# A change to a kernel

A Trainium2 kernel in Tile for eight cores. Each change is traced through the code before it is run; then its result is given, and at the end why.

## The inputs

From the reference program:

~~~python
kernel_name = 'mk_conv_seq_d2_conv_nchw256_95fe4f'
~~~

The reference program's inputs, by name, type and shape, before any split over the cores:

~~~text
x: bfloat16 [4, 256, 64, 64]
L0_conv_Wq: bfloat16 [32, 256]
L0_conv_bq: bfloat16 [32]
L0_conv_Wk: bfloat16 [32, 256]
L0_conv_bk: bfloat16 [32]
L0_conv_Wv: bfloat16 [256, 256]
L0_conv_bv: bfloat16 [256]
L0_conv_gamma: bfloat16 [1]
L1_conv_theta_w: bfloat16 [32, 256]
L1_conv_theta_b: bfloat16 [32]
L1_conv_phi_w: bfloat16 [32, 256]
L1_conv_phi_b: bfloat16 [32]
L1_conv_g_w: bfloat16 [128, 256]
L1_conv_g_b: bfloat16 [128]
L1_conv_out_w: bfloat16 [256, 128]
L1_conv_out_b: bfloat16 [256]
L1_conv_gamma: bfloat16 [1]
~~~

## The kernel

This version passes the check below. Lines that stand in the diff are not repeated here, as marked.

~~~python
import concourse.bass as bass
import concourse.mybir as mybir
from concourse.masks import make_identity
from concourse.libnrt import (
    PhysicalAddress,
    get_dma_mask_from_physical,
    logical_to_physical_core_id,
)
from concourse.kernels.custom_comms.operand import DstId, remote_transfer
BF = mybir.dt.bfloat16
FH = mybir.dt.float16
F32 = mybir.dt.float32
AF = mybir.ActivationFunctionType
ALU = mybir.AluOpType
AX = mybir.AxisListType
NT = 4096
HT = 1024
NB = 4
SUB0 = 512
KEYS1 = 1024
def input_shard_spec():
    return {}
def _phys(arm, rank):
    lg = arm.logical - arm.logical % 8 + rank
    return logical_to_physical_core_id(lg, arm.node_id_4, trn_type="TRN2")
def _send(tcc, arm, moves, sem):
    me = _phys(arm, arm.logical % 8)
    parts = []
    for i, (rank_to, dst, src) in enumerate(moves):
        to = _phys(arm, rank_to)
        pa = PhysicalAddress.from_phys(to)
        parts.append(remote_transfer(
            dst_ids=[DstId(rid=pa.rid, pnc=pa.pnc)],
            dma_engine_mask=get_dma_mask_from_physical(me, to) & _share(i, len(moves)),
            remote_sem=sem.sem,
            src=src,
            dst=dst,
        ))
    tcc.remote_dma_fused(parts)
def _share(i, n):
    return sum(1 << e for e in range(16) if e % n == i)
def _nsem(arm, rank_from, rank_to, i=0, n=1):
    mask = get_dma_mask_from_physical(_phys(arm, rank_from), _phys(arm, rank_to)) & _share(i, n)
    return bin(mask).count("1")
def kernel(tc, ins, outs):
    nc = tc.nc
    out = outs[0]
    pe, act, dve, pool, sp = nc.tensor, nc.scalar, nc.vector, nc.gpsimd, nc.sync
    PE, POOL, SP = mybir.EngineType.PE, mybir.EngineType.Pool, mybir.EngineType.SP
    pid = sp.partition_id()
    gcol = pid // 4 * 4
    tok0 = pid % 4 * 1024
    tok1 = (pid + 2) % 4 * 1024
    x_d = ins["x"].rearrange("b (k p) h w -> p (b k) (h w)", p=128)
# ... lines 55 to 66 stand in the diff
        xt = [cp.tile([128, 2, 512], BF, name=f"xt{c}") for c in range(6)]
        def load_x(c):
            m, t0 = [(0, tok0), (0, tok0), (0, tok1), (0, tok1), (1, tok0), (1, tok0)][c]
            sp.dma_start(out=xt[c][:], in_=x_d[:, bass.ds(gcol + m * 2, 2), bass.ds(t0 + (c % 2) * 512, 512)])
        def xsl(m, c):
            return xt[c + 4 * m]
# ... lines 73 to 86 stand in the diff
        act.dma_start(out=wv[:], in_=ins["L0_conv_Wv"][:, :].rearrange("(t p) c -> p t c", p=128))
        warm = cp.tile([128, 1], F32, name="warm")
        dve.memset(warm[:], 0.0)
        act.activation(warm[:], warm[:], AF.Exp)
        for c in range(1, 6):
            load_x(c)
        w2b = cp.tile([64, 256], BF, name="w2b")
        sp.dma_start(out=w2b[0:32, :], in_=ins["L1_conv_theta_w"][:, :])
        sp.dma_start(out=w2b[32:64, :], in_=ins["L1_conv_phi_w"][:, :])
        gw = cp.tile([128, 256], BF, name="gw")
        sp.dma_start(out=gw[:], in_=ins["L1_conv_g_w"][:, :])
        ow = cp.tile([128, 2, 128], BF, name="ow")
        sp.dma_start(out=ow[:], in_=ins["L1_conv_out_w"][:, :].rearrange("(t p) c -> p t c", p=128))
        bvo = cp.tile([128, 5], BF, name="bvo")
        sp.dma_start(out=bvo[:, 0:2], in_=ins["L0_conv_bv"][:].rearrange("(k p) -> p k", p=128))
        gm = cp.tile([128, 2], BF, name="gm")
        sp.dma_start(out=gm[:, 0:1], in_=ins["L0_conv_gamma"][:].unsqueeze(0).to_broadcast([128, 1]))
        sp.dma_start(out=gm[:, 1:2], in_=ins["L1_conv_gamma"][:].unsqueeze(0).to_broadcast([128, 1]))
# ... lines 105 to 111 stand in the diff
            return qv[m][it // 4][lo:lo + 64, o:o + 128].bitcast(FH)
        def v_(m, it):
            o = 256 + (it % 4) * 257
            return qv[m][it // 4][:, o:o + 257]
        kt = cp.tile([128, 2 * HT], FH, name="kt")
        mz = cp.tile([128, 16, 128], FH, name="mz")
        mz1 = cp.tile([128, 16, 128], FH, name="mz1")
        x1 = cp.tile([128, 2, 2 * HT], BF, name="x1")
# ... lines 120 to 127 stand in the diff
        owT = cp.tile([128, 256], BF, name="owT")
        gmf = cp.tile([128, 2], F32, name="gmf")
# ... lines 130 to 193 stand in the diff
                it = e * 2 + h
                for k in range(2):
                    pe.matmul(p[:, h * 256:(h + 1) * 256], lhsT=xsl(m, c)[:, k, it * 128:(it + 1) * 128],
                              rhs=wvT[:, k, :], start=(h == 0 and k == 0), stop=(h == 1 and k == 1),
                              skip_group_check=True)
            dst = qv[m][c][:, 256 + e * 514:256 + (e + 1) * 514].rearrange("p (t c) -> p t c", t=2)[:, :, 0:256]
            src = p[:].rearrange("p (t c) -> p t c", t=2)
            if eng is act:
                act.activation(dst, src, AF.Copy)
            else:
# ... lines 204 to 233 stand in the diff
            for arm in tc.SwitchCoreId([POOL], n=256):
                me = arm.logical % 8
                if send:
                    _send(tcc, arm, [(me ^ d, tiles[2 + 3 * c + d - 1][:], tiles[c][:]) for d in (1, 2, 3)], sem)
                if wait:
                    tcc.wait_inc(sem, sum(_nsem(arm, me ^ d, me, d - 1, 3) for d in (1, 2, 3)),
                                 acquire=[tiles[2 + 3 * c + d - 1][:] for d in (1, 2, 3)])
        def xqv(m, c, **kw):
            exchange(qv[m], c, tcc.sems[2 + c], **kw)
        def mate(c, wait):
            for arm in tc.SwitchCoreId([POOL], n=256):
                me = arm.logical % 8
                if not wait:
                    _send(tcc, arm, [(me ^ 1, qv[0][4 + c][:], qv[0][c][:])], tcc.sems[c // 2])
                else:
                    tcc.wait_inc(tcc.sems[c // 2], 2 * _nsem(arm, me ^ 1, me),
                                 acquire=[qv[0][4 + i][:] for i in (c - 1, c)])
# ... lines 251 to 288 stand in the diff
            e1 = wk.tile([128, 257], F32, name="e1")
            act.activation(e0[:], acc[0][:, 0:257], AF.Copy)
            dve.tensor_copy(e1[:], acc[1][:, 0:257])
            return e0, e1
        def ev0b(o, j, e):
            es_ = wk.tile([128, 257], F32, name="es")
            dve.tensor_tensor(es_[:], e[0][:], e[1][:], ALU.add)
            rr = wk.tile([128, 1], F32, name="rr")
            dve.reciprocal(rr[:], es_[:, 256:257])
            dve.tensor_scalar(o[:, j, :], es_[:, 0:256], rr[:], gmf[:, 0:1], ALU.mult, ALU.mult)
# ... lines 299 to 337 stand in the diff
        def av1(m, b, u):
# ... lines 339 to 345 stand in the diff
                    for j in range(2):
# ... lines 347 to 354 stand in the diff
            acc = acc1.pop((m, b))
            o = wk.tile([128, 2, 128], BF, name="o1")
            rr = wk.tile([128, 2], F32, name="rr1")
            e0 = wk.tile([128, 2, 129], F32, name="f0")
            es_ = wk.tile([128, 2, 129], F32, name="fs")
            act.activation(e0[:], acc[0][:, 0:258].rearrange("p (a b) -> p a b", a=2), AF.Copy)
            dve.tensor_tensor(es_[:], acc[1][:, 0:258].rearrange("p (a b) -> p a b", a=2), e0[:], ALU.add)
            dve.reciprocal(rr[:], es_[:, :, 128:129].rearrange("p a b -> p (a b)"))
            for q in range(2):
                dve.tensor_scalar(o[:, q, :], es_[:, q, 0:128], rr[:, q:q + 1], gmf[:, 1:2], ALU.mult, ALU.mult)
# ... lines 365 to 402 stand in the diff
                    if kind == 0:
                        lhsT = q_(m, 4 * s + 2 * u + r)
                        src = kt
                    else:
# ... lines 407 to 428 stand in the diff
        A, B = 0, 1
        items = [(0, A, b, s) for b in range(4) for s in range(8)]
        items += [(0, B, b, s) for b in (0, 1) for s in range(8)]
        items += [(1, A, 0, 0), (1, A, 0, 1)]
# ... lines 433 to 491 stand in the diff
            if kind == 0 and s == 7:
                held = []
                def mid():
                    for j in range(2):
                        av0(m, b, s, acc, j)
                        if j == 0:
                            held.append(ev0a(acc[0]))
                S(nxt, mid)
                for f, a in extra[i]:
                    f(*a)
                o = wk.tile([128, 2, 256], BF, name="o")
                held.append(ev0a(acc[1]))
                for j in range(2):
# ... lines 505 to 512 stand in the diff
                for j in range(2):
                    av0(m, b, s, acc, j)
            else:
# ... lines 516 to 521 stand in the diff
~~~

## The check

Each version is built for the chip and then run in the instruction-level simulator with its race detector on. The run must end, and the outputs must be finite and agree with the reference within bounds. A version can fail by a data race, a semaphore race, a deadlock, NaN or inf, wrong values, a read of memory that it has not written, or a refusal by the build. The simulator fills memory that was never written with NaN and refuses most reads of bytes that still belong to an earlier tile. Tile gives a tile its slot at its first write; tiles of one tag take their slots in the order in which the code first writes them, while other ready work may be reordered; a deadlock over slots is found when the kernel is built. The race detector takes semaphore waits and drains, with what follows from them, as order. Queue order serves between TensorE's matmuls and transposes, except in the row-tile case below; on another engine it does not order a compute instruction's write after an earlier compute instruction's read, whatever the distance. It also counts as data races, when nothing orders them, two engines on one PSUM bank and 32-partition quadrant, reads included; two matmuls from different row tiles of one tiling mode into one bank and quadrant; and two Pool instructions in which different Q7 cores both read or both write the same 16 partitions, the cores being counted from each operand's start partition. A wait on an engine's compute instruction covers its earlier compute instructions. Most reads of SBUF or PSUM bytes last written under another tensor's name are refused, padding included.

## Change 1, to the kernel above

~~~diff
--- before.py
+++ after.py
@@ -55,12 +55,12 @@
     import contextlib
     with contextlib.ExitStack() as es:
         cp = es.enter_context(tc.sbuf_pool(name="const", bufs=1))
-        ps_s = es.enter_context(tc.psum_pool(name="ps_s", bufs=4))
+        ps_s = es.enter_context(tc.psum_pool(name="ps_s", bufs=2))
         ps_a = es.enter_context(tc.psum_pool(name="ps_a", bufs=4))
-        pp = es.enter_context(tc.sbuf_pool(name="pp", bufs=4))
+        pp = es.enter_context(tc.sbuf_pool(name="pp", bufs=6))
         wk = es.enter_context(tc.sbuf_pool(name="wk", bufs=2))
-        def sbank(dt=F32):
-            return ps_s.tile([128, 512 if dt == F32 else 1024], dt, name="s")
+        def spair():
+            return ps_s.tile([128, 2, 512], F32, name="s")
         w2 = cp.tile([64, 256], BF, name="w2")
         act.dma_start(out=w2[0:32, :], in_=ins["L0_conv_Wq"][:, :])
         act.dma_start(out=w2[32:64, :], in_=ins["L0_conv_Wk"][:, :])
@@ -73,14 +73,16 @@
         load_x(0)
         b4 = cp.tile([128, 4], BF, name="b4")
         dve.memset(b4[:], 0.0)
-        for col in (0, 3):
-            for r0 in (32, 96):
-                dve.memset(b4[r0:r0 + 1, col:col + 1], 1.0)
-        def load_b(eng, col, n):
-            for r0 in (0, 64):
+        sc = cp.tile([128, 1], BF, name="sc")
+        dve.memset(sc[:], 0.0)
+        for r0 in (0, 64):
+            dve.memset(b4[r0 + 32:r0 + 33, 0:1], 1.0)
+            dve.memset(sc[r0:r0 + 32, :], 1.0)
+        def load_b(eng, col, n, off=0):
+            for r0 in (off, off + 64):
                 eng.dma_start(out=b4[r0:r0 + 32, col:col + 1], in_=ins[n][:].unsqueeze(1))
         load_b(pool, 0, "L0_conv_bq")
-        load_b(act, 1, "L0_conv_bk")
+        load_b(act, 1, "L0_conv_bk", 32)
         ident = cp.tile([128, 128], BF, name="ident")
         make_identity(nc, ident[:])
         wv = cp.tile([128, 2, 256], BF, name="wv")
@@ -105,7 +107,7 @@
         sp.dma_start(out=bvo[:, 2:4], in_=ins["L1_conv_out_b"][:].rearrange("(k p) -> p k", p=128))
         sp.dma_start(out=bvo[:, 4:5], in_=ins["L1_conv_g_b"][:].unsqueeze(1))
         load_b(sp, 2, "L1_conv_theta_b")
-        load_b(sp, 3, "L1_conv_phi_b")
+        load_b(sp, 3, "L1_conv_phi_b", 32)
         qv = [[cp.tile([128, 256 + 4 * 257], BF, name=f"qv{m}{c}") for c in range(8)] for m in range(2)]
         def q_(m, it):
             lo, o = 64 * (it % 2), (it % 4) // 2 * 128
@@ -120,8 +122,8 @@
         tht = cp.tile([128, 2 * HT], FH, name="tht")
         kv = [[cp.tile([128, 128 + 129], BF, name=f"kv{m}{i}") for i in range(8)] for m in range(2)]
         recv = [[cp.tile([128, 8, 512], BF, name=f"recv{m}{i}") for i in range(4)] for m in range(2)]
-        wz = cp.tile([128, 2, 2, 128], BF, name="wz")
-        wz1 = cp.tile([128, 2, 2, 128], BF, name="wz1")
+        wz = cp.tile([128, 2, 128], BF, name="wz")
+        wz1 = cp.tile([128, 2, 128], BF, name="wz1")
         identh = cp.tile([128, 128], FH, name="identh")
         wvT = cp.tile([128, 2, 256], BF, name="wvT")
         gwT = cp.tile([128, 2, 128], BF, name="gwT")
@@ -130,64 +132,65 @@
         gb = cp.tile([128, 4], F32, name="gb")
         zz = cp.tile([128, 512], BF, name="zz")
         dve.memset(zz[:], 0.0)
-        dve.memset(wz[:], 0.0)
+        dve.memset(kt[:], 0.0)
         dve.memset(mz[:, 0:4, :], 0.0)
         for m, c in [(0, 0), (0, 1), (0, 2), (0, 3), (1, 0), (1, 1)]:
             dve.memset(qv[m][c][:, 256:256 + 4 * 257].rearrange("p (t c) -> p t c", t=4)[:, :, 256:257], 1.0)
         dve.tensor_copy(identh[:], ident[:])
-        pool.memset(wz1[:], 0.0)
         pool.memset(mz[:, 4:16, :], 0.0)
         for i in range(4):
             pool.memset(kv[i // 2][i % 2][:, 256:257], 1.0)
+            pool.memset(kv[i // 2][i % 2][:, 0:128], 0.0)
+            for r0 in (32, 96):
+                pool.memset(kv[i // 2][i % 2][r0:r0 + 1, 0:128].bitcast(FH), 1.0)
         pool.memset(mz1[:], 0.0)
         es.enter_context(tc.manual_schedule(engines={PE, mybir.EngineType.Activation, mybir.EngineType.DVE}))
         tcc = es.enter_context(tc.collective(
             replica_groups=[list(range(8))],
             shared_outs=[t[:] for l in (qv[0][2:], qv[1][2:], kv[0][2:], kv[1][2:], recv[0], recv[1]) for t in l],
-            sems=16,
+            sems=24,
         ))
+        def half_tile(ap, blk, j):
+            return ap[:, blk * 256:(blk + 1) * 256].rearrange("p (h j t) -> p j h t", h=2, j=2)[:, j]
         def abank():
             return ps_a.tile([128, 512], F32, name="a")
         def tr_w(w, z):
-            p = sbank(BF)
+            p = spair()
+            pb = p[:, 0, :].bitcast(BF)
             for k in range(2):
-                pe.transpose(p[:, k * 64:(k + 1) * 64], w[:, k * 128:(k + 1) * 128], ident[0:64, 0:64])
-            pv = p[:, 0:128].rearrange("p (k g m) -> p k g m", k=2, g=2)
-            dve.tensor_copy(z[:, :, :, 0:32], pv)
-            act.activation(z[:, :, :, 64:96], pv, AF.Copy)
+                pe.transpose(pb[:, k * 64:(k + 1) * 64], w[:, k * 128:(k + 1) * 128], ident[0:64, 0:64])
+            pv = pb[:, 0:128].rearrange("p (k m) -> p k m", k=2)
+            dve.tensor_copy(z[:, :, 0:64], pv)
+            act.activation(z[:, :, 64:128], pv, AF.Copy)
         pw = abank()
         for _ in range(9):
             pe.matmul(pw[:], lhsT=zz[:, 0:128], rhs=zz[:], start=True, stop=True)
         tr_w(w2, wz)
         def tr_v():
-            p = sbank(BF)
+            p = spair()
+            pb = p[:, 0, :].bitcast(BF)
             for k in range(2):
                 for t in range(2):
                     o = (k * 2 + t) * 128
-                    pe.transpose(p[:, o:o + 128], wv[:, t, k * 128:(k + 1) * 128], ident[:])
-            dve.tensor_copy(wvT[:], p[:, 0:512].rearrange("p (k m) -> p k m", k=2))
-        def proj(w, g, xs):
-            p = sbank()
+                    pe.transpose(pb[:, o:o + 128], wv[:, t, k * 128:(k + 1) * 128], ident[:])
+            dve.tensor_copy(wvT[:], pb[:, 0:512].rearrange("p (k m) -> p k m", k=2))
+        def qkproj(m, c, withk=True):
+            p = spair()
             for k in range(2):
-                pe.matmul(p[:], lhsT=w[:, k, g, :], rhs=xs(k), start=(k == 0), stop=(k == 1))
-            return p
-        def x1s(m, c):
-            o = m * HT + c * 512
-            return lambda k: x1[:, k, o:o + 512]
-        def qproj(m, c, eng=None):
-            p = proj(wz, 0, lambda k: xsl(m, c)[:, k, :])
+                pe.matmul(p[:, 0, :], lhsT=wz[:, k, :], rhs=xsl(m, c)[:, k, :], start=(k == 0), stop=(k == 1))
             for r in range(2):
                 lo = slice(64 * r, 64 * r + 64)
                 dst = qv[m][c][lo, 0:256].bitcast(FH).rearrange("p (u t) -> p u t", u=2)
-                src = p[lo, :].rearrange("p (u r t) -> p r u t", u=2, r=2)[:, r]
-                if eng is act or (eng is None and r):
-                    act.activation(dst, src, AF.Identity, bias=b4[lo, 0:1])
+                src = p[lo, 0, :].rearrange("p (u r t) -> p r u t", u=2, r=2)[:, r]
+                if r:
+                    act.activation(dst, src, AF.Identity, bias=b4[lo, 0:1], scale=sc[lo, :])
                 else:
-                    dve.tensor_scalar(dst, src, b4[lo, 0:1], None, ALU.add)
-        def kproj(m, c):
-            p = proj(wz, 1, lambda k: xsl(m, c)[:, k, :])
-            o = m * HT + c * 512
-            act.activation(kt[:, o:o + 512], p[:], AF.Identity, bias=b4[:, 1:2])
+                    dve.tensor_scalar(dst, src, sc[lo, :], b4[lo, 0:1], ALU.mult, ALU.add)
+            if withk:
+                o = m * HT + c * 512
+                for r in range(2):
+                    a, b_ = slice(64 * r, 64 * r + 32), slice(64 * r + 32, 64 * r + 64)
+                    act.activation(kt[a, o:o + 512], p[b_, 0, :], AF.Identity, bias=b4[b_, 1:2])
         def vproj(m, c, e, eng, pool_):
             p = pool_()
             for h in range(2):
@@ -204,30 +207,33 @@
                 dve.tensor_copy(dst, src)
         def maxpass(lhs, rhs, t0, mzt):
             n = sum(r[1] for r in rhs)
-            p = [sbank(), sbank()]
+            p = spair()
             for i, (rt, w) in enumerate(rhs):
                 for r in range(2):
                     s0 = 64 * r
-                    pe.matmul(p[r][:, i * w:(i + 1) * w], lhsT=lhs[s0:s0 + 64, (t0 + r) * 128:(t0 + r + 1) * 128],
+                    pe.matmul(p[:, r, i * w:(i + 1) * w], lhsT=half_tile(lhs[s0:s0 + 64, :], t0 // 2, r),
                               rhs=rt[s0:s0 + 64, :], start=(i == 0), stop=(i == len(rhs) - 1), skip_group_check=True)
-            for r in range(2):
-                m = wk.tile([128, 1], F32, name="m")
-                dve.tensor_reduce(m[:], p[r][:, 0:n], AX.X, ALU.max, negate=True)
-                dve.tensor_copy(mzt[:, t0 + r, :].rearrange("p (a b) -> p a b", a=2)[:, :, 32:33],
-                                m[:].unsqueeze(1).to_broadcast([128, 2, 1]))
+            m = wk.tile([128, 2], F32, name="m")
+            dve.tensor_reduce(m[:], p[:, :, 0:n], AX.X, ALU.max, negate=True)
+            dve.tensor_copy(mzt[:, t0:t0 + 2, :].rearrange("p t (a b) -> p t a b", a=2)[:, :, :, 32],
+                            m[:].unsqueeze(2).to_broadcast([128, 2, 2]))
         def mrow(t0, n, mzt, target):
-            p = sbank()
+            p = spair()
             for t in range(n):
-                pe.matmul(p[:, t * 128:(t + 1) * 128], lhsT=mzt[:, t0 + t, :], rhs=identh[:],
-                          start=(t == 0), stop=(t == n - 1), skip_group_check=True)
-            sl = target[:, t0 * 128:(t0 + n) * 128]
-            dve.tensor_tensor(sl, sl, p[:, 0:n * 128], ALU.add)
+                for h in range(2):
+                    lo = slice(64 * h, 64 * h + 64)
+                    pe.matmul(p[:, h, t * 64:(t + 1) * 64], lhsT=mzt[lo, t0 + t, :], rhs=identh[lo, lo],
+                              start=(t == 0), stop=(t == n - 1), skip_group_check=True)
+            for i in range(n // 2):
+                o = t0 * 128 + i * 256
+                sl = target[:, o:o + 256].rearrange("p (h c) -> p h c", h=2)
+                dve.tensor_tensor(sl, sl, p[:, :, i * 128:(i + 1) * 128], ALU.add)
         def mp0(m, b):
             maxpass(kt, [(qv[m][0][:, 0:256].bitcast(FH), 256)], m * 8 + 2 * b, mz)
         def mr0(m, b):
             mrow(m * 8 + 2 * b, 2, mz, kt)
-        def mp1(m, t):
-            maxpass(tht, [(kv[m][i][:, 0:128].bitcast(FH), 128) for i in (0, 2)], m * 8 + t, mz1)
+        def mp1(m, b):
+            maxpass(tht, [(kv[m][i][:, 0:128].bitcast(FH), 128) for i in (0, 2)], m * 8 + 2 * b, mz1)
         def mr1(m, c):
             mrow(m * 8 + 4 * c, 4, mz1, tht)
         def exchange(tiles, c, sem, send=True, wait=True):
@@ -251,38 +257,36 @@
         def vp(m, c):
             vproj(m, c, 0, act, abank)
             vproj(m, c, 1, dve, abank)
-        qproj(0, 0)
-        kproj(0, 0)
+        qkproj(0, 0)
         tr_v()
         mp0(0, 0)
         vp(0, 0)
         mate(0, False)
-        qproj(0, 1)
+        qkproj(0, 1)
         mr0(0, 0)
         vp(0, 1)
         mate(1, False)
         for c in (2, 3):
-            qproj(0, c)
+            qkproj(0, c, False)
             vp(0, c)
             mate(c, False)
         for c in (1, 3):
             mate(c, True)
         for c in (0, 1):
-            qproj(1, c)
+            qkproj(1, c)
             vp(1, c)
         for c in (0, 1):
             xqv(1, c)
-        spair = {}
+        pts = {}
         def av0(m, b, s, acc, j):
-            pt = spair[0, m, b, s]
+            pt = pts[0, m, b, s]
             for r in range(2):
                 for u in range(2):
                     it = 4 * s + 2 * u + r
                     for h in range(2):
                         first = s == 0 and r == 0 and u == 0
                         last = s == 7 and r == 1 and u == 1
-                        o = u * 256 + j * 128
-                        pe.matmul(acc[j][h][:, 0:257], lhsT=pt[64 * h:64 * h + 64, r, o:o + 128],
+                        pe.matmul(acc[j][h][:, 0:257], lhsT=half_tile(pt[64 * h:64 * h + 64, r, :], u, j),
                                   rhs=v_(m, it)[64 * h:64 * h + 64, :], start=first, stop=last)
         def ev0a(acc):
             e0 = wk.tile([128, 257], F32, name="e0")
@@ -299,39 +303,48 @@
         outs0 = {}
         def tr0(m, b):
             o = outs0.pop((m, b))
-            p = sbank(BF)
+            p = spair()
             for c in range(2):
                 for j in range(2):
-                    pe.transpose(p[:, c * 256 + j * 128:c * 256 + (j + 1) * 128], o[:, j, c * 128:(c + 1) * 128], ident[:])
+                    q = (c * 2 + j) * 64
+                    for h in range(2):
+                        lo = slice(64 * h, 64 * h + 64)
+                        pe.matmul(p[:, h, q:q + 64], lhsT=o[lo, j, c * 128:(c + 1) * 128], rhs=ident[lo, lo],
+                                  start=(q == 0), stop=(q == 192), skip_group_check=True)
             o0 = m * HT + b * 256
             for c in range(2):
-                dve.scalar_tensor_tensor(x1[:, c, o0:o0 + 256], p[:, c * 256:(c + 1) * 256], gb[:, c:c + 1],
-                                         xsl(m, b // 2)[:, c, (b % 2) * 256:(b % 2 + 1) * 256], ALU.add, ALU.add)
-        def pool4(p):
-            m = wk.tile([128, 128], F32, name="pm")
-            dve.tensor_reduce(m[:].rearrange("p (h w) -> p h w", h=4),
-                              p[:].rearrange("p (h a w b) -> p h w a b", h=4, a=2, w=32), AX.XY, ALU.max)
-            return m
-        def p_phi(m, c):
-            t = pool4(proj(wz1, 1, x1s(m, c)))
-            dve.tensor_scalar(kv[m][c][:, 0:128].bitcast(FH), t[:], b4[:, 3:4], None, ALU.add)
+                dve.scalar_tensor_tensor(
+                    x1[:, c, o0:o0 + 256].rearrange("p (h t) -> p h t", h=2),
+                    p[:, :, c * 128:(c + 1) * 128], gb[:, c:c + 1],
+                    xsl(m, b // 2)[:, c, (b % 2) * 256:(b % 2 + 1) * 256].rearrange("p (h t) -> p h t", h=2),
+                    ALU.add, ALU.add)
         gqs = {}
-        def p_g(m, c):
-            p = sbank()
+        def proj1(m, b):
+            c, e = divmod(b, 2)
+            o = m * HT + b * 256
+            p = spair()
             for k in range(2):
-                pe.matmul(p[:], lhsT=gwT[:, k, :], rhs=x1s(m, c)(k), start=(k == 0), stop=(k == 1))
-            mg = pool4(p)
-            gq = wk.tile([128, 128], BF, name="gq")
-            dve.tensor_scalar(gq[:], mg[:], bvo[:, 4:5], None, ALU.add)
-            gqs[m, c] = gq
-        def p_th(m, c):
-            p = proj(wz1, 0, x1s(m, c))
-            o = m * HT + c * 512
-            act.activation(tht[:, o:o + 512], p[:], AF.Identity, bias=b4[:, 2:3])
+                pe.matmul(p[:, 0, 0:256], lhsT=wz1[:, k, :], rhs=x1[:, k, o:o + 256], start=(k == 0), stop=(k == 1))
+            for k in range(2):
+                pe.matmul(p[:, 1, 0:256], lhsT=gwT[:, k, :], rhs=x1[:, k, o:o + 256], start=(k == 0), stop=(k == 1))
+            if e == 0:
+                gqs[m, c] = wk.tile([128, 128], BF, name="gq")
+            mx = wk.tile([128, 2, 64], F32, name="mx")
+            for i in range(2):
+                dve.tensor_reduce(mx[:, i, :].rearrange("p (h w) -> p h w", h=2),
+                                  p[:, i, 0:256].rearrange("p (h a w b) -> p h w a b", h=2, a=2, w=32), AX.XY, ALU.max)
+            for r in range(2):
+                a, b_ = slice(64 * r, 64 * r + 32), slice(64 * r + 32, 64 * r + 64)
+                dve.tensor_scalar(kv[m][c][a, e * 64:(e + 1) * 64].bitcast(FH), mx[b_, 0, :], b4[b_, 3:4], None, ALU.add)
+            dve.tensor_scalar(gqs[m, c][:, e * 64:(e + 1) * 64], mx[:, 1, :], bvo[:, 4:5], None, ALU.add)
+            act.activation(tht[:, o:o + 256], p[:, 0, 0:256], AF.Identity, bias=b4[:, 2:3], scale=sc[:])
         def p_gt(m, c):
-            p = sbank(BF)
-            pe.transpose(p[:, 0:128], gqs.pop((m, c))[:], ident[:])
-            dve.tensor_copy(kv[m][c][:, 128:256], p[:, 0:128])
+            p = spair()
+            gq = gqs.pop((m, c))
+            for h in range(2):
+                lo = slice(64 * h, 64 * h + 64)
+                pe.matmul(p[:, h, 0:64], lhsT=gq[lo, :], rhs=ident[lo, lo], start=True, stop=True)
+            dve.tensor_copy(kv[m][c][:, 128:256].rearrange("p (h c) -> p h c", h=2), p[:, :, 0:64])
             exchange(kv[m], c, tcc.sems[4 + 2 * m + c])
         acc1 = {}
         order = [[0, 2, 3, 4], [1, 5, 6, 7]]
@@ -339,7 +352,7 @@
             if u == 0:
                 acc1[m, b] = [abank() for _ in range(2)]
             acc = acc1[m, b]
-            pt = spair.pop((1, m, b, u))
+            pt = pts.pop((1, m, b, u))
             for r in range(2):
                 for t in range(2):
                     g_ = kv[m][order[u][2 * t + r]][:, 128:257]
@@ -347,8 +360,7 @@
                         for h in range(2):
                             first = u == 0 and r == 0 and t == 0 and j == 0
                             last = u == 1 and r == 1 and t == 1 and j == 1
-                            o = t * 256 + j * 128
-                            pe.matmul(acc[h][:, j * 129:(j + 1) * 129], lhsT=pt[64 * h:64 * h + 64, r, o:o + 128],
+                            pe.matmul(acc[h][:, j * 129:(j + 1) * 129], lhsT=half_tile(pt[64 * h:64 * h + 64, r, :], t, j),
                                       rhs=g_[64 * h:64 * h + 64, :], start=first, stop=last, skip_group_check=True)
         o1s = {}
         def fin1(m, b):
@@ -365,38 +377,41 @@
             o1s[m, b] = o
         def fin2a(m, b):
             o = o1s.pop((m, b))
-            p = sbank(BF)
+            p = spair()
             for j in range(2):
-                pe.transpose(p[:, j * 128:(j + 1) * 128], o[:, j, :], ident[:])
+                for h in range(2):
+                    lo = slice(64 * h, 64 * h + 64)
+                    pe.matmul(p[:, h, j * 64:(j + 1) * 64], lhsT=o[lo, j, :], rhs=ident[lo, lo],
+                              start=(j == 0), stop=(j == 1), skip_group_check=True)
             oT = wk.tile([128, 256], BF, name="oT")
-            dve.tensor_copy(oT[:], p[:, 0:256])
+            dve.tensor_copy(oT[:].rearrange("p (h t) -> p h t", h=2), p[:, :, 0:128])
             o1s[m, b] = oT
         def fin2b(m, b):
             oT = o1s.pop((m, b))
             rv = recv[m][b]
-            sem = tcc.sems[8 + 4 * m + b]
-            p = sbank()
+            s0, s1 = tcc.sems[8 + 8 * m + 2 * b], tcc.sems[9 + 8 * m + 2 * b]
+            p = spair()
             for c in range(2):
-                pe.matmul(p[:, c * 256:(c + 1) * 256], lhsT=owT[:, c * 128:(c + 1) * 128], rhs=oT[:], start=(c == 0),
-                          stop=(c == 1), skip_group_check=True)
+                pe.matmul(p[:, c, 0:256], lhsT=owT[:, c * 128:(c + 1) * 128], rhs=oT[:], start=True, stop=True)
             o0 = m * HT + b * 256
             for c in range(2):
-                dve.scalar_tensor_tensor(rv[:, 0, c * 256:(c + 1) * 256], p[:, c * 256:(c + 1) * 256],
+                dve.scalar_tensor_tensor(rv[:, 0, c * 256:(c + 1) * 256], p[:, c, 0:256],
                                          gb[:, 2 + c:3 + c], x1[:, c, o0:o0 + 256], ALU.add, ALU.add)
             for arm in tc.SwitchCoreId([POOL, SP], n=256):
                 me = arm.logical % 8
                 if me:
-                    _send(tcc, arm, [(0, rv[:, me, :], rv[:, 0, :])], sem)
+                    _send(tcc, arm, [(0, rv[:, me, :], rv[:, 0, :])], s0 if me < 4 else s1)
                 else:
-                    tcc.wait_inc(sem, sum(_nsem(arm, r, 0) for r in range(1, 8)), acquire=[rv[:, 1:8, :]])
                     for g in range(2):
+                        src = [r for r in range(4 * g, 4 * g + 4) if r]
+                        tcc.wait_inc((s0, s1)[g], sum(_nsem(arm, r, 0) for r in src), acquire=[rv[:, src[0]:src[-1] + 1, :]])
                         for k in range(2):
                             dst = out[2 * g + m, k * 128:(k + 1) * 128].rearrange("p h w -> p (h w)")
                             dst = dst.rearrange("p (r t) -> p r t", r=4)[:, :, b * 256:(b + 1) * 256]
                             sp.dma_start(out=dst, in_=rv[:, 4 * g:4 * g + 4, k * 256:(k + 1) * 256])
         def S(item, mid=None):
             kind, m, b, s = item
-            ps = [sbank(), sbank()]
+            ps = spair()
             for u in range(2):
                 for r in range(2):
                     lo = slice(64 * r, 64 * r + 64)
@@ -407,22 +422,26 @@
                         lhsT = kv[m][order[s][2 * u + r]][:, 0:128].bitcast(FH)[lo, :]
                         src = tht
                     o0 = m * HT + b * 256
-                    pe.matmul(ps[r][:, u * 256:(u + 1) * 256], lhsT=lhsT, rhs=src[lo, o0:o0 + 256],
+                    pe.matmul(ps[:, r, u * 256:(u + 1) * 256], lhsT=lhsT, rhs=src[lo, o0:o0 + 256],
                               start=(u == 0), stop=(u == 1), skip_group_check=True)
             pt = pp.tile([128, 2, 512], BF, name="pt")
-            act.activation(pt[:, 0, :], ps[0][:], AF.Exp)
-            if mid is not None:
+            if mid is None:
+                act.activation(pt[:], ps[:], AF.Exp)
+            else:
+                act.activation(pt[:, 0, :], ps[:, 0, :], AF.Exp)
                 mid()
-            act.activation(pt[:, 1, :], ps[1][:], AF.Exp)
-            spair[item] = pt
+                act.activation(pt[:, 1, :], ps[:, 1, :], AF.Exp)
+            pts[item] = pt
         def W():
             tr_w(w2b, wz1)
-            p2 = sbank(BF)
+        def W2():
+            p = spair()
+            pb = p[:, 0, :].bitcast(BF)
             for k in range(2):
-                pe.transpose(p2[:, k * 128:(k + 1) * 128], gw[:, k * 128:(k + 1) * 128], ident[:])
-                pe.transpose(p2[:, 256 + k * 128:256 + (k + 1) * 128], ow[:, k, :], ident[:])
-            dve.tensor_copy(gwT[:], p2[:, 0:256].rearrange("p (k m) -> p k m", k=2))
-            dve.tensor_copy(owT[:], p2[:, 256:512])
+                pe.transpose(pb[:, k * 128:(k + 1) * 128], gw[:, k * 128:(k + 1) * 128], ident[:])
+                pe.transpose(pb[:, 256 + k * 128:256 + (k + 1) * 128], ow[:, k, :], ident[:])
+            dve.tensor_copy(gwT[:], pb[:, 0:256].rearrange("p (k m) -> p k m", k=2))
+            dve.tensor_copy(owT[:], pb[:, 256:512])
             dve.tensor_copy(gmf[:], gm[:])
             dve.tensor_scalar(gb[:, 0:2], bvo[:, 0:2], gmf[:, 0:1], None, ALU.mult)
             dve.tensor_scalar(gb[:, 2:4], bvo[:, 2:4], gmf[:, 1:2], None, ALU.mult)
@@ -433,59 +452,41 @@
         items += [(0, B, 2, s) for s in range(8)]
         items += [(1, A, 1, 0), (1, A, 1, 1)]
         items += [(0, B, 3, s) for s in range(8)]
-        items += [(1, A, 2, 0), (1, A, 2, 1), (1, A, 3, 0), (1, A, 3, 1)]
-        items += [(1, B, 0, 0), (1, B, 1, 0), (1, B, 0, 1), (1, B, 1, 1)]
-        items += [(1, B, 2, 0), (1, B, 2, 1), (1, B, 3, 0), (1, B, 3, 1)]
         pos = {it: i for i, it in enumerate(items)}
         extra = [[] for _ in range(len(items) + 8)]
         def at(kind, m, b, s, f, *a):
             extra[pos[kind, m, b, s]].append((f, a))
         at(0, A, 0, 0, W)
-        at(0, A, 0, 0, kproj, A, 1)
-        at(0, A, 0, 1, kproj, B, 0)
-        at(0, A, 0, 1, kproj, B, 1)
+        at(0, A, 0, 1, W2)
         for m in (A, B):
-            for b in range(4):
-                if b < 3:
-                    at(0, m, b + 1, 2, tr0, m, b)
-                    at(0, m, b, 3, mp0, m, b + 1)
-                    at(0, m, b, 5, mr0, m, b + 1)
-            at(0, m, 2, 4, p_phi, m, 0)
-            at(0, m, 2, 5, p_g, m, 0)
+            for b in range(3):
+                at(0, m, b + 1, 2, tr0, m, b)
+                at(0, m, b, 3, mp0, m, b + 1)
+                at(0, m, b + 1, 4, proj1, m, b)
+                at(0, m, b, 5, mr0, m, b + 1)
             at(0, m, 2, 6, p_gt, m, 0)
-            at(0, m, 3, 1, p_th, m, 0)
         at(0, A, 3, 3, mp0, B, 0)
         at(0, A, 3, 5, mr0, B, 0)
-        at(0, A, 3, 4, mp1, A, 0)
-        at(0, A, 3, 6, mp1, A, 2)
-        at(0, B, 0, 3, mr1, A, 0)
+        at(0, A, 3, 6, mp1, A, 0)
+        at(0, B, 0, 1, mp1, A, 1)
         at(0, B, 0, 2, tr0, A, 3)
-        at(0, B, 0, 4, p_phi, A, 1)
-        at(0, B, 0, 5, p_g, A, 1)
+        at(0, B, 0, 4, proj1, A, 3)
         at(0, B, 0, 6, p_gt, A, 1)
-        at(0, B, 1, 1, p_th, A, 1)
-        at(0, B, 1, 4, mp1, A, 4)
-        at(0, B, 1, 6, mp1, A, 6)
-        at(0, B, 2, 3, mr1, A, 1)
+        at(0, B, 1, 1, mr1, A, 0)
+        at(0, B, 1, 6, mp1, A, 2)
+        at(0, B, 2, 1, mp1, A, 3)
+        at(0, B, 3, 1, mr1, A, 1)
         at(0, B, 3, 3, mp1, B, 0)
-        at(0, B, 3, 4, mp1, B, 2)
+        at(0, B, 3, 5, mp1, B, 1)
         at(0, B, 3, 6, mr1, B, 0)
-        at(1, A, 2, 1, tr0, B, 3)
-        at(1, A, 3, 0, p_phi, B, 1)
-        at(1, A, 3, 0, p_g, B, 1)
-        at(1, A, 3, 1, p_gt, B, 1)
-        at(1, B, 0, 0, p_th, B, 1)
-        at(1, B, 1, 0, mp1, B, 4)
-        at(1, B, 1, 0, mp1, B, 6)
-        at(1, B, 0, 1, mr1, B, 1)
         for it in items:
             if it[0] == 1 and it[3] == 1:
-                extra[pos[it] + 2].append((fin2a, it[1:3]))
-                extra[pos[it] + 3].append((fin2b, it[1:3]))
+                extra[pos[it] + 3].append((fin2a, it[1:3]))
+                extra[pos[it] + 6].append((fin2b, it[1:3]))
         S(items[0])
         acc = None
         for i, it in enumerate(items):
-            nxt = items[i + 1] if i + 1 < len(items) else None
+            nxt = items[i + 1] if i + 1 < len(items) else (1, A, 2, 0)
             kind, m, b, s = it
             if kind == 0 and s == 0:
                 acc = [[abank() for _ in range(2)] for _ in range(2)]
@@ -505,8 +506,7 @@
                     ev0b(o, j, held[j])
                 outs0[m, b] = o
                 continue
-            if nxt is not None:
-                S(nxt)
+            S(nxt)
             for f, a in extra[i]:
                 f(*a)
             if kind == 0:
@@ -516,6 +516,52 @@
                 av1(m, b, s)
                 if s == 1:
                     fin1(m, b)
-        for l in extra[len(items):]:
-            for f, a in l:
-                f(*a)
+        def s1(m, b, u):
+            S((1, m, b, u))
+        s1(A, 2, 1)
+        av1(A, 2, 0)
+        s1(A, 3, 0)
+        tr0(B, 3)
+        av1(A, 2, 1)
+        s1(A, 3, 1)
+        proj1(B, 3)
+        av1(A, 3, 0)
+        p_gt(B, 1)
+        fin1(A, 2)
+        s1(B, 0, 0)
+        av1(A, 3, 1)
+        fin1(A, 3)
+        mp1(B, 2)
+        s1(B, 1, 0)
+        av1(B, 0, 0)
+        mp1(B, 3)
+        fin2a(A, 2)
+        av1(B, 1, 0)
+        fin2b(A, 2)
+        mr1(B, 1)
+        fin2a(A, 3)
+        s1(B, 2, 0)
+        fin2b(A, 3)
+        s1(B, 3, 0)
+        s1(B, 0, 1)
+        av1(B, 0, 1)
+        fin1(B, 0)
+        s1(B, 1, 1)
+        av1(B, 1, 1)
+        fin1(B, 1)
+        s1(B, 2, 1)
+        av1(B, 2, 0)
+        fin2a(B, 0)
+        s1(B, 3, 1)
+        av1(B, 2, 1)
+        fin1(B, 2)
+        fin2b(B, 0)
+        av1(B, 3, 0)
+        fin2a(B, 1)
+        av1(B, 3, 1)
+        fin1(B, 3)
+        fin2b(B, 1)
+        fin2a(B, 2)
+        fin2b(B, 2)
+        fin2a(B, 3)
+        fin2b(B, 3)
~~~

### Trace

1. Hunks in order.
- Pools: `ps_s` goes from four one-bank slots to two `spair` slots `[128, 2, 512]` F32 (two banks each); `pp` 4 to 6.
- `b4` columns 1 and 3 move to rows 32 and 96; new `sc` mask.
- `wz`/`wz1` become `[128, 2, 128]`.
- Setup: `kt` zeroed on DVE; Pool zeroes `kv[..][:, 0:128]` and writes ones to single rows 32 and 96; `sems=24`.
- `half_tile`, `qkproj`, `maxpass` and `mrow` on bank pairs.
- Schedule of the prologue; `spair` dict renamed `pts`.
- `tr0`, `p_gt`, `fin2a`: transposes become 64-row identity matmuls; `proj1` takes the place of `p_phi`, `p_g` and `p_th`.
- `fin2b`: two semaphores per block.
- `S`, `W`, `W2`, item list and an explicit tail.

2. PSUM space. One `spair` tile holds 2 × 512 × 4 = 4096 bytes, two banks. Two slots give 4 banks, and `ps_a` has 4 of 2 KiB. The total is 8 of 8, so it fits.

3. Row tiles into one bank? `maxpass` writes `p[:, r, ...]` with rows `s0 = 64 * r`; `mrow`, `tr0`, `p_gt` and `fin2a` write `p[:, h, ...]` with rows `lo` of `h`; `S` writes `ps[:, r, ...]`. Each row tile has its own bank. In `proj1`, `fin2b` and `qkproj` K is 128. `av0` uses `acc[j][h]`, one bank per `h`. Closed by those indices. `tr0` starts at q = 0 and runs through 64, 128, 192 in each bank, so one start clears each bank before its group.

4. Does the token permutation return? `half_tile` with j picks tokens h·128 + j·64 + t and puts them at output partition 64h + t. In `mrow`, h = 1, tile t = 1 writes `p[:, 1, 64:128]`; the target view `(h c)` sends that to 128 + 64 + t, the token chosen by j = 1. For `mr1`, t = 3 lands at columns 192:256, the second i block, j = 1. `tr0` writes q = (c·2 + j)·64 and reads `p[:, :, c*128:(c+1)*128]` into x1's `(h t)` view, the same map; `fin2a` does likewise. `p_gt` sends channel 64h + c to `kv` column 128 + 64h + c. The values agree.

5. Are the bias rows right? `tr_w` fills all 128 columns of `wz` as q, k, q, k, so the dropped memset is not needed. `qkproj` gives p·`sc` + `b4[:, 0]`: rows 0:32 hold q plus bias, row 32 holds 0 + 1.0, the rest 0. `kt[a]` takes `p[b_]` with `b4[b_, 1:2]`, loaded by `load_b(act, 1, "L0_conv_bk", 32)` at rows 32 and 96. Rows 32:64 of `kt` come from `dve.memset(kt[:], 0.0)`, and `mrow` adds the negated maximum at 32 and 96. `tht` has `sc` likewise, and `kv` rows 32 and 96 are ones. No unwritten row is read. Both DVE pointer scalars in `qkproj` are BF, the equal-dtype condition the Trainium skill's VectorE page sets. The ScalarE page allows a `[128,1]` scale; it gives no dtype rule for it, so a small doubt stays on the bf16 `sc`.

6. Order of producers. `proj1(A, 0)` runs at (0,A,1,4), `proj1(A, 1)` at (0,A,2,4), `p_gt(A, 0)` at (0,A,2,6), `mp1(A, 0)` at (0,A,3,6), `mp1(A, 1)` at (0,B,0,1), `mr1(A, 0)` at (0,B,1,1), before `S` of (1,A,0,0). `proj1(A, 3)` at (0,B,0,4) precedes `p_gt(A, 1)` at step 6. In the tail, `proj1(B, 3)` precedes `p_gt(B, 1)`, then `mp1(B, 2)`, `mp1(B, 3)`, `mr1(B, 1)`, then `s1(B, 2, 0)`. Every key in `pts` and `gqs` exists when popped.

7. Slots in the tail. `ps_a`: A2 and A3 hold four banks; `fin1(A, 2)` and `fin1(A, 3)` release them before `av1(B, 0, 0)`. B0 and B1 then hold four, both finished before `av1(B, 2, 0)`. `pt`: B20, B30, B11 and B21 are four live tiles, below 6. `o1`: B0 and B1 are live, and `fin2a(B, 0)` precedes `fin1(B, 2)`. Each `spair` tile is consumed by code printed before the next two are taken. No cycle appears.

8. Semaphores. The highest index is 9 + 8 + 6 = 23 of 24. Ranks 1 to 3 send on `s0`, 4 to 7 on `s1`; rank 0 waits for those sums, acquiring `rv[:, 1:4]` and `rv[:, 4:8]` before the matching output DMA. No two waits share increments.

9. The Pool setup. For each i it issues `pool.memset(kv[i // 2][i % 2][:, 256:257], 1.0)`, then the `[:, 0:128]` zeroing, then `pool.memset(kv[i // 2][i % 2][r0:r0 + 1, 0:128].bitcast(FH), 1.0)` for r0 = 32, 96. With cores counted from the operand's start, the full memset gives partitions 32–47 to core 2 and 96–111 to core 6; the one-row memset at 32 or 96 runs on core 0. Different cores thus write the same 16 partitions.

10. Is that ordered? Within one `kv` tile the zeroing and the one-row write overlap in bytes, so Tile records a write-after-write and may place a wait. Across tiles it is different: i = 0 ends with core 0 writing rows 32 and 96 of `kv[0][0]`, and i = 1 starts with `kv[0][1][:, 256:257]`, where cores 2 and 6 write those partitions. These are different tiles with no shared byte and no printed wait. The last i is followed by `pool.memset(mz1[:], 0.0)`, the same pattern. The Trainium skill's GPSIMD page says consecutive Pool instructions are no barrier between the Q7 cores. The check counts the pair as a race without asking for shared bytes. The removed code had such row writes only on DVE, and the printed Pool memsets all started at partition 0.

11. Weighing. Arithmetic, PSUM, slots and semaphores close. The Pool memsets at rows 32 and 96 beside full-height memsets of other tiles have no printed order, and they run in setup, before anything else could fail. What remains open is whether Tile adds a wait between Pool instructions of differing start partition; the printed lines show none. The bf16 scale ranks second. The forecast is a data race on Pool.

Verdict before the run: it fails with a data race (chance of passing: 42 in 100).

### Result

The version was refused by the build.

~~~text
AssertionError: matmul: the stationary operand (lhsT) lowers to [[2048, 64], [128, 2], [1, 64]], which must be a [K, M] pattern with exactly one free dimension (got 3 dims including the partition dim); slice or rearrange lhsT so its free dims merge (the compiler back end: "RHS AP can only have one free dimension")
~~~

## Trying a fix

The message refuses a stationary operand with two free dimensions, `[128, 2], [1, 64]`. `half_tile` makes them: its view `p (h j t) -> p j h t` with j fixed steps 128 over h and 1 over t, and these do not merge. The 2048 is the row of `kt`, `2 * HT` elements, and 64 its partitions, so `maxpass` in `mp0(0, 0)` is the first such call in the code; `av0` and `av1` pass the same shape from `pt`. The change added `half_tile`; contiguous slices stood there before. A repair needs one step per tile while h still splits the 256 tokens into halves of 128. Taking every second token does this: partition 64h + t of tile j holds token 128h + 2t + j. The identity matmuls in `mrow`, `tr0` and `fin2a` must then write columns 2t + j, and the paired DVE views stay as they are.

~~~diff
--- before.py
+++ after.py
@@ -151,6 +151,8 @@
             sems=24,
         ))
+        def alt(ap, j):
+            return ap.rearrange("p (t j) -> p j t", j=2)[:, j]
         def half_tile(ap, blk, j):
-            return ap[:, blk * 256:(blk + 1) * 256].rearrange("p (h j t) -> p j h t", h=2, j=2)[:, j]
+            return alt(ap[:, blk * 256:(blk + 1) * 256], j)
         def abank():
             return ps_a.tile([128, 512], F32, name="a")
@@ -223,5 +225,6 @@
                 for h in range(2):
                     lo = slice(64 * h, 64 * h + 64)
-                    pe.matmul(p[:, h, t * 64:(t + 1) * 64], lhsT=mzt[lo, t0 + t, :], rhs=identh[lo, lo],
+                    pe.matmul(alt(p[:, h, t // 2 * 128:(t // 2 + 1) * 128], t % 2),
+                              lhsT=mzt[lo, t0 + t, :], rhs=identh[lo, lo],
                               start=(t == 0), stop=(t == n - 1), skip_group_check=True)
             for i in range(n // 2):
@@ -310,5 +313,6 @@
                     for h in range(2):
                         lo = slice(64 * h, 64 * h + 64)
-                        pe.matmul(p[:, h, q:q + 64], lhsT=o[lo, j, c * 128:(c + 1) * 128], rhs=ident[lo, lo],
+                        pe.matmul(alt(p[:, h, c * 128:(c + 1) * 128], j),
+                                  lhsT=o[lo, j, c * 128:(c + 1) * 128], rhs=ident[lo, lo],
                                   start=(q == 0), stop=(q == 192), skip_group_check=True)
             o0 = m * HT + b * 256
@@ -382,5 +386,5 @@
                 for h in range(2):
                     lo = slice(64 * h, 64 * h + 64)
-                    pe.matmul(p[:, h, j * 64:(j + 1) * 64], lhsT=o[lo, j, :], rhs=ident[lo, lo],
+                    pe.matmul(alt(p[:, h, 0:128], j), lhsT=o[lo, j, :], rhs=ident[lo, lo],
                               start=(j == 0), stop=(j == 1), skip_group_check=True)
             oT = wk.tile([128, 256], BF, name="oT")
~~~

Every `half_tile` operand now has one free dimension, step 2 and count 128. The three identity-matmul helpers fill even and odd columns of each 128-column group, so `kt`, `tht`, `x1` and `oT` keep natural token order. Banks, starts and slot counts are unchanged. The new risk is the stepped PSUM output. The larger one is what the build refusal hid: the Pool memsets at rows 32 and 96 of step 9 may still race, which keeps the odds near even. Chance of passing: 45 in 100.

The patched version stopped with an error in the simulator.

~~~text
concourse.bass_interp.WorkerFailure: Worker process crashed during simulation: 1 (exit code 1), 2 (exit code 1), 3 (exit code 1), 4 (exit code 1), 5 (exit code 1), 6 (exit code 1), 7 (exit code 1), 8 (exit code 1)
Worker 1 raised AssertionError: InstActivation's scale access pattern must be float32, not bfloat16
(The other workers' errors are in this exception's `raised`, and on stderr.)
~~~

### A second try, on top of the first

The build accepts the first patch, so the refusal of the stationary operand is gone and another fault that it hid now shows. The simulator asks for float32 in an Activation's scale and finds bfloat16. Step 5 left a small doubt on this. The change made `sc` with `BF` and passes it as `scale=sc[lo, :]` in `qkproj` and as `scale=sc[:]` in `proj1`; all eight workers run `qkproj(0, 0)` first. Both Activation calls need a float32 mask. `sc` itself cannot simply become `F32`: the DVE half of `qkproj` reads it together with `b4`, which is `BF`, and two pointer scalars of one Vector instruction must share a dtype. So a float32 copy, `scf`, serves the two Activation calls. The mask holds only 0.0 and 1.0, so the copy is exact.

~~~diff
--- before.py
+++ after.py
@@ -79,4 +79,6 @@
             dve.memset(b4[r0 + 32:r0 + 33, 0:1], 1.0)
             dve.memset(sc[r0:r0 + 32, :], 1.0)
+        scf = cp.tile([128, 1], F32, name="scf")
+        dve.tensor_copy(scf[:], sc[:])
         def load_b(eng, col, n, off=0):
             for r0 in (off, off + 64):
@@ -186,5 +188,5 @@
                 src = p[lo, 0, :].rearrange("p (u r t) -> p r u t", u=2, r=2)[:, r]
                 if r:
-                    act.activation(dst, src, AF.Identity, bias=b4[lo, 0:1], scale=sc[lo, :])
+                    act.activation(dst, src, AF.Identity, bias=b4[lo, 0:1], scale=scf[lo, :])
                 else:
                     dve.tensor_scalar(dst, src, sc[lo, :], b4[lo, 0:1], ALU.mult, ALU.add)
@@ -342,5 +344,5 @@
                 dve.tensor_scalar(kv[m][c][a, e * 64:(e + 1) * 64].bitcast(FH), mx[b_, 0, :], b4[b_, 3:4], None, ALU.add)
             dve.tensor_scalar(gqs[m, c][:, e * 64:(e + 1) * 64], mx[:, 1, :], bvo[:, 4:5], None, ALU.add)
-            act.activation(tht[:, o:o + 256], p[:, 0, 0:256], AF.Identity, bias=b4[:, 2:3], scale=sc[:])
+            act.activation(tht[:, o:o + 256], p[:, 0, 0:256], AF.Identity, bias=b4[:, 2:3], scale=scf[:])
         def p_gt(m, c):
             p = spair()
~~~

Both Activation scales are now float32, and the DVE call keeps two bfloat16 scalars. The bias stays bfloat16, as in the version that passed, though beside a float32 pointer scale it is untried. One element per partition and one DVE copy are added, tracked like any tile. The values after `qkproj` have not been checked by a run, and the Pool memsets of step 9 remain open as a race, so the odds stay near even. Chance of passing: 56 in 100.

The patched version passed the check.

The run confirms both patches together, with the stepped outputs and a bfloat16 bias beside a float32 scale; the patched version was not run on a chip. Together they cure both faults and keep the change, giving up contiguous PSUM writes in `mrow`, `tr0` and `fin2a` and the 64-column contiguous runs of `half_tile`. The first try's "A repair needs" is too strong: contiguous 128-token tiles are a legal `lhsT` too, though the code that restores the token order would then have to change.

## Why change 1 failed

Two rules decide the case, each stated by a message. A stationary operand must have exactly one free dimension once those that can merge have merged (`perf_mode=DoubleRow` apart), and an Activation's scale given as an access pattern must be float32.

Before the change the printed calls broke neither rule. `maxpass`, `av0` and `av1` sliced 128 contiguous columns, and the printed Activation calls of the projections took no scale. The two h blocks of `half_tile` would merge only if the h step equalled 64 × 1. A step of 2 over 128 columns needs no merging.

The mask came with the joined projection: one matmul now yields q and k rows together, and `sc` has to clear the k rows. The first fault hid the second, since the build refused the kernel before any Activation was simulated. The Vector calls may keep the bfloat16 `sc`, because a pointer scalar there is read at its own dtype.

On a chip. The build refuses this version, so no program exists and nothing reaches a chip.

The trace in hindsight. Step 4 stopped short; its arithmetic is right. It worked out the tokens that `half_tile` picks and closed with "The values agree", but never asked whether that view may be a `lhsT`. Writing out its steps would have shown the two dimensions. Step 3 checked banks only.

Step 5 named the second fault as "a small doubt" on the bf16 `sc`, and step 11 ranked it second, behind the race. The first try's run bore the doubt out.

Steps 9 to 11 put the race on `pool.memset(kv[i // 2][i % 2][r0:r0 + 1, 0:128].bitcast(FH), 1.0)`. The patched version keeps those memsets and the detector reported nothing in its run. The overlap of cores was counted rightly, and the hazard is real on trn2; the printed lines do not show what ordered the pairs in that run. Step 11's "before anything else could fail" is false, since a build refusal comes before any run.

Step 7 counts B20, B30, B11 and B21 live together, but `av1(B, 1, 1)` stands before `s1(B, 2, 1)`, so three are live. The bound of 6 holds either way.

To carry over. When a change reorders the columns of a matmul's stationary operand through a rearranged view, write out the view's steps and counts and check that its free dimensions merge into one. When it adds a per-partition scale to an Activation, check that the scale tile is float32.
